# A change to a kernel

A Trainium2 kernel in raw Bass for eight cores. Each change is traced through the code before it is run; then its result is given, and at the end why.

## The inputs

From the reference program:

~~~python
kernel_name = 'mk_flamingo_gated_d1_seqx_r8_2c33f2'
~~~

The reference program's inputs, by name, type and shape, before any split over the cores:

~~~text
x: float32 [128, 64, 128]
ctx_1024: float32 [128, 64, 128]
mask_BxS2_ff1: float32 [128, 64]
g_xattn: float32 [1]
g_ffn: float32 [1]
L0_xattn_wq: float32 [128, 128]
L0_xattn_bq: float32 [128]
L0_xattn_wk: float32 [128, 128]
L0_xattn_bk: float32 [128]
L0_xattn_wv: float32 [128, 128]
L0_xattn_bv: float32 [128]
L0_ffn_gate_w: float32 [16, 128]
L0_ffn_expert_bias: float32 [16]
L0_ffn_w1: float32 [16, 128, 128]
L0_ffn_w2: float32 [16, 128, 128]
L0_ffn_w3: float32 [16, 128, 128]
L0_ffn_sw1: float32 [128, 128]
L0_ffn_sw2: float32 [128, 128]
L0_ffn_sw3: float32 [128, 128]
~~~

## The kernel

This version passes the check below. Parts that the changes do not touch are left out, as marked.

~~~python
from contextlib import ExitStack
import numpy as np
import concourse.bass as bass
from concourse import mybir
F32 = mybir.dt.float32
F32R = mybir.dt.float32r
F16 = mybir.dt.float16
U32 = mybir.dt.uint32
ALU = mybir.AluOpType
ACT = mybir.ActivationFunctionType
AX_X = mybir.AxisListType.X
CORES = 8
BATCH_ALL, SEQ, DIM = 128, 64, 128
HEADS, DH = 16, 8
EXPERTS, TOP_K = 16, 4
BATCH = BATCH_ALL // CORES
TOKENS = BATCH * SEQ
TILES = TOKENS // 128
QT = 256
QB, QTILES = QT // SEQ, QT // 128
QUARTERS = TOKENS // QT
PROJ = ((0, 1), (1, 2), (2, 4))
CHUNKS = ((0, 2), (2, 4))
GROUPS, GH = 4, 4
PAIRS = HEADS // 2
TERMS = 3
SROWS = TERMS * 32 + 2
KROWS = SROWS + 2
VCOLS = 2 * DH + 1
STEPS = EXPERTS + 1
RING = 4
GATE_GROUPS = ((0, 1), (1, 3), (3, 7), (7, 11), (11, EXPERTS))
WARM = 7
SHIFT = 16.0
SHIFT_PAIR = float(np.full(2, SHIFT, np.float16).view(np.float32)[0])
SCALE = float(1.0 / np.sqrt(DH))
EPS = 1e-5
NEVER = 1e30
PIECES = ((0, 3), (3, 8), (8, 13), (13, STEPS))
PACK_A = {"wk3": GROUPS * 96, "bk3": GROUPS, "ident": 128}
PACK_B = {"wq3": GROUPS * 96, "wv": DIM, "bq3": GROUPS, "head": GH, "tanh_in": 2, "bv": DIM, "ebias": EXPERTS,
          "ids": EXPERTS, "gateT": EXPERTS, "wq": DIM, "wk": DIM, "bq": 1, "bk": 1}
def attend(q, fill):
    def ahead(step, quarter, *batches):
        if quarter >= QUARTERS:
            return []
        return [(step, quarter * QB + b) for b in batches] if batches else [(step, quarter)]
# ... lines 48 to 66 left out
def schedule():
    s = [("ln1_stats", 0), ("ln1_scale", 0), ("k_fast", 0), ("xT", 0), ("ln1_stats", 1), ("q_fast", 0), ("diag", 0)]
    s += [("q_slow", 1), ("k_slow", 1), ("q_rest", 1), ("k_rest", 1), ("q_stack", 1), ("k_stack", 1), ("scores", 0)]
    s += [("scores", 1), ("w_high", 0), ("w_rest", 0), ("max", 0), ("max", 1), ("scores", 2), ("scores", 3)]
    s += [("w_high", 1), ("w_rest", 1), ("w_high", 2), ("w_rest", 2), ("k_slow", 2), ("max", 2), ("max", 3)]
    s += [("neg", 0), ("maxT", 0), ("ln1_scale", 1), ("k_rest", 2), ("small", 0), ("v", 0), ("v_sum", 0), ("xT", 1)]
    s += [("q_slow", 2), ("v_split", 0), ("diag", 1), ("q_rest", 2)]
    s += attend(0, {0: [("scores", 4), ("scores", 5), ("max", 4), ("max", 5)],
                    3: [("q_stack", 2), ("k_stack", 2), ("v", 1), ("v_sum", 1)], 5: [("v_split", 1)], 6: [("w2_load", 0)]})
    s += attend(1, {2: [("v", 2)], 3: [("v_sum", 2), ("w2_high", 0), ("v_split", 2), ("ln2_stats", 0), ("w2_high", 1),
                                       ("w2_high", 2)]})
    s += attend(2, {1: [("ln2_stats", 1), ("w2_rest", 0), ("w2_rest", 1), ("w2_rest", 2)],
                    2: [("ln2_scale", 0), ("ln2_scale", 1)],
                    3: [("x2T", 0), ("x2T", 1), ("x2_rest", 0), ("x2_rest", 1)]})
    s += attend(3, {0: [("logits", 0)] + [("router", 0, part) for part in range(6)], 1: [("pv", 10), ("pv", 11)],
                    2: [("w_high", 3), ("gexp", 0), ("silu_table", 0), ("up", 0, 0), ("router", 0, 6), ("router", 0, 7)],
                    3: [("norm", 5), ("up", 0, 1), ("gateT", 0)], 5: [("up", 1, 0)]})
    table = {(0, 0): [("w_rest", 3)], (0, 1): [("w2_high", 3), ("norm", TILES - 1), ("ln2_stats", 2)],
             (0, 2): [("ln2_scale", 2), ("ln2_stats", 3)], (0, 3): [("ln2_scale", 3), ("w2_rest", 3)],
             (0, 4): [("x2T", 2)], (0, 5): [("x2_rest", 2), ("x2T", 3)], (0, 6): [("x2_rest", 3)],
             (0, 8): [("logits", 1), ("router", 1, 0), ("router", 1, 1)], (0, 9): [("router", 1, 2), ("router", 1, 3)],
             (0, 10): [("router", 1, 4)], (0, 11): [("router", 1, 5)],
             (0, 12): [("gexp", 1), ("router", 1, 6), ("router", 1, 7)], (0, 15): [("gateT", 1)],
             (1, 4): [("y", 0)], (1, 6): [("out", 0)]}
    for c in range(len(CHUNKS)):
        for step in range(STEPS):
            s += table.get((c, step), []) + [("ffn", c, step)]
    return s + [("downs", 1), ("y", 1), ("out", 1)]
def after(eng, sem, count):
    if count > 0:
        eng.wait_ge(sem, count)
def build(nc, x, ctxT, mask, pack_a, pack_b, w1T, w2T, w3T, out):
    with ExitStack() as ctx:
        def sb(name, shape, dt=F32):
            return ctx.enter_context(nc.sbuf_tensor(name, shape, dt))
        def sem(name):
            return ctx.enter_context(nc.semaphore(name))
        def sems(name, n):
            return [sem(f"{name}{i}") for i in range(n)]
        x_t = x.rearrange("b s d -> (b s) d").rearrange("(t p) d -> p t d", p=128)
        out_t = out.rearrange("b s d -> (b s) d").rearrange("(t p) d -> p t d", p=128)
        mask_scr = nc.dram_tensor("mask_scr", [2, TOKENS], F16, kind="Internal").ap()
        q_scr, k_scr = (nc.dram_tensor(n, [128, 2, TOKENS], F16, kind="Internal").ap() for n in ("q_scr", "k_scr"))
        gate_scr = nc.dram_tensor("gate_scr", [EXPERTS, TOKENS], F32, kind="Internal").ap()
# ... lines 111 to 125 left out
        bearer = sb("bearer", [128, 1])
        w1_h, w1_l, w3_h, w3_l = (sb(n, [128, STEPS, 128], F32R) for n in ("w1_h", "w1_l", "w3_h", "w3_l"))
        w2_h, w2_l = (sb(n, [128, STEPS, 128], F32R) for n in ("w2_h", "w2_l"))
        x_s, xn, x1 = (sb(n, [128, TILES, DIM]) for n in ("x_s", "xn", "x1"))
# ... lines 130 to 134 left out
        LATE = TOKENS - QT * PROJ[0][1]
# ... lines 136 to 142 left out
        neg_max = sb("neg_max", [128, QUARTERS, 2, QB * GROUPS * 2], F16)
        maxT_s = sb("maxT_s", [2 * QB * GROUPS * 2, QUARTERS, 128], F16)
        probs, probs_h, probs_l = (sb(n, [128, RING, 512], dt)
                                   for n, dt in (("probs", F32), ("probs_h", F16), ("probs_l", F16)))
        prob, prob_h, prob_l = ([m[:, i, :] for i in range(RING)] for m in (probs, probs_h, probs_l))
        inv_sum = sb("inv_sum", [128, TILES, PAIRS, 2])
        x2_h, x2_l = sb("x2_h", [128, TOKENS], F32R), sb("x2_l", [128, TOKENS], F32R)
        lg, biased, chosen, masked, shifted, gexp, gate = (
            sb(n, [128, TILES, EXPERTS]) for n in ("lg", "biased", "chosen", "masked", "shifted", "gexp", "gate"))
        top8, top8_at = sb("top8", [128, TILES, 8]), sb("top8_at", [128, TILES, 8], U32)
        top_at = sb("top_at", [128, TILES, 8])
        hit = sb("hit", [128, TOP_K, TILES, EXPERTS])
        top, gsum, ginv = (sb(n, [128, TILES]) for n in ("top", "gsum", "ginv"))
        gateTr = xnT[0:EXPERTS, :]
        CH = QT * max(b - a for a, b in CHUNKS)
        gated_hid = prob[2:4]
        silu, hid = ([m[:, 2 * i:2 * i + 2, :].rearrange("p r n -> p (r n)").bitcast(F32) for i in range(2)]
                          for m in (probs_l, probs_h))
        u_h, u_l = ([sb(f"{n}{i}", [128, CH], F32R) for i in range(3)] for n in ("u_h", "u_l"))
        gate_b = sb("gate_b", [128, EXPERTS, CH])
        STAGED = 3 * STEPS * 128
        staged = gate_b.rearrange("p e t -> p (e t)")[:, EXPERTS * CH - STAGED:]
        w1_in, w3_in, w2_in = (staged[:, i * STEPS * 128:(i + 1) * STEPS * 128].rearrange("p (e i) -> p e i", i=128)
                               for i in range(3))
        yT = v_s.rearrange("p t d -> p (t d)")[:, 0:CH]
        bank = [ctx.enter_context(nc.psum_tensor(f"bank{i}", [128, 512], F32)) for i in range(8)]
        H1, H3, Y, O, W, M = (0, 1), (2, 4), (3, 5), 4, (5, 6), 7
        K_BANKS = (0, 1, 2, 3)
        Q_BANKS = (4, 5, 6, 0)
        KEY_BANKS = (None, 7, 4)
        V_BANKS = (3, 2, 2)
        X2_BANKS = (2, 7, 5, 6)
        OUT_BANKS = (6, 7)
        def out_bank(t):
            return Y[0] if t % 2 else O
        d_pack_a, d_pack_b, d_mask, d_mask_scr, d_mask_k = (
            sem(n) for n in ("d_pack_a", "d_pack_b", "d_mask", "d_mask_scr", "d_mask_k"))
        d_x, d_ctx, d_out = sems("d_x", len(CHUNKS)), sems("d_ctx", len(PROJ)), sem("d_out")
        d_w1, d_w3, d_w2 = sems("d_w1_", len(PIECES)), sems("d_w3_", len(PIECES)), sem("d_w2")
        d_q_scr, d_q, d_k_scr, d_k = sem("d_q_scr"), sem("d_q"), sem("d_k_scr"), sem("d_k")
        d_max, d_scr = sems("d_max", QUARTERS), sem("d_scr")
        d_gate = sems("d_gate", len(GATE_GROUPS))
        c_tanh, c_mask, c_id16, c_gate, c_bv = (
            sem(f"c_{n}") for n in ("tanh", "mask", "id16", "gate", "bv"))
        z_stack, z_v, z_ones = sem("z_stack"), sem("z_v"), sem("z_ones")
        w_hi, w_lo, w2_hi, w2_lo = (sem(n) for n in ("w_hi", "w_lo", "w2_hi", "w2_lo"))
        ln_stats, ln_mv, ln_ve, ln_rs, ln_neg, ln_shift, ln1_xn, ln2_x2 = (
            sem(f"ln_{n}") for n in ("stats", "mv", "ve", "rs", "neg", "shift", "xn", "x2"))
        z_half, z_warm = sem("z_half"), sem("z_warm")
        xT_t, xT_c = sem("xT_t"), sem("xT_c")
        k3_mm, k3_hi, k3_lo, q3_mm, q3_hi, q3_lo = (
            sem(n) for n in ("k3_mm", "k3_hi", "k3_lo", "q3_mm", "q3_hi", "q3_lo"))
        q_mm, q_hi, q_lo, k_mm, k_hi, k_lo = (sem(n) for n in ("q_mm", "q_hi", "q_lo", "k_mm", "k_hi", "k_lo"))
        v_mm, v_sum, v_hi, v_lo = (sem(n) for n in ("v_mm", "v_sum", "v_hi", "v_lo"))
        q_diagd, s_mm, s_max, s_neg, s_negl, m_t, m_c = (
            sem(f"a_{n}") for n in ("q_diagd", "s_mm", "s_max", "s_neg", "s_negl", "m_t", "m_c"))
        st_mm, p_exp, p_lo, pv_mm, o_inv, o_norm, x1_add = (
            sem(f"a_{n}") for n in ("st_mm", "p_exp", "p_lo", "pv_mm", "o_inv", "o_norm", "x1_add"))
        x2_t, x2_hi, x2_lo, lg_mm, r_chain, r_exp, g_done, g_t, g_c = (
            sem(f"r_{n}") for n in ("x2_t", "x2_hi", "x2_lo", "lg_mm", "chain", "exp", "done", "g_t", "g_c"))
        h1_mm, h3_mm, f_silu, f_hid, f_gated, f_uh, f_ul, w2_mm = (
            sem(f"f_{n}") for n in ("h1_mm", "h3_mm", "silu", "hid", "gated", "uh", "ul", "w2_mm"))
        y_c, y_t, y_out = sem("t_y_c"), sem("t_y_t"), sem("t_y_out")
        STACK = TERMS * 16
        LAST = STEPS * len(CHUNKS) - 1
        ROUTER, ROUTER_EXP = 13, 11
        def tiles(part):
            return range(part[0] * QTILES, part[1] * QTILES)
        def tile_slice(part):
            return slice(part[0] * QTILES, part[1] * QTILES)
        def cols(part):
            return slice(part[0] * QT, part[1] * QT)
        def width(part):
            return QT * (part[1] - part[0])
        def late(part):
            return slice(cols(part).start - width(PROJ[0]), cols(part).stop - width(PROJ[0]))
        def proj_of(q):
            return next(i for i, (a, b) in enumerate(PROJ) if a <= q < b)
        def chunk_of(q):
            return next(i for i, (a, b) in enumerate(CHUNKS) if a <= q < b)
        def expert(f):
            c, s = divmod(f, STEPS)
            return s - 1 if c == 0 else (s + 1) % STEPS - 1
        def gated_ready(eng, f):
            if expert(f) < 0:
                eng.wait_ge(f_hid, f + 1)
            else:
                eng.wait_ge(f_gated, gated(f + 1))
        def probs_done(eng, f):
            if f < 2:
                eng.wait_ge(pv_mm, 2 * TILES - RING + 2 * f + 2)
                eng.wait_ge(p_lo, 2 * TILES - 1 + f)
        def gated(f):
            return sum(expert(i) >= 0 for i in range(f))
        def v_view(m, t, b):
            return m[64 * b:64 * b + 64, t, :, b * VCOLS:b * VCOLS + 2 * DH]
        def v_rows(t, b):
            return v_s[64 * b:64 * b + 64, t, :].rearrange("p t (a d) -> p t a d", a=PAIRS)
        def half_tiles(c, half):
            a = CHUNKS[c][0] * QTILES + half * QTILES
            return slice(a, a + QTILES)
        def diag_slot(q):
            return slice(q % 2 * QB, q % 2 * QB + QB)
        def stack_batches(q):
            return q_stack[0:SROWS, :, q * QT:(q + 1) * QT].rearrange("r g (b n) -> r b g n", n=SEQ)
        def spread_maxima(eng, q):
            eng.wait_ge(m_c, q + 1)
            eng.dma_start(
                q_diag[SROWS:KROWS, diag_slot(q), :, :, :].rearrange("h b g (a j) s -> h (b g a) (j s)", j=2),
                maxT_s[:, q, :]).then_inc(d_max[q], 16)
        block = ctx.enter_context(nc.Block())
        @block.sync
        def _(sp):
            def load_x(i):
                sp.dma_start(x_s[:, tile_slice(CHUNKS[i]), :], x_t[:, tile_slice(CHUNKS[i]), :]).then_inc(d_x[i], 16)
            def load_ctx(i):
                sp.dma_start(ctx_s[:, cols(PROJ[i])], ctxT[:, cols(PROJ[i])]).then_inc(d_ctx[i], 16)
            def load_weights(n):
                a, b = PIECES[n]
                for w_in, w, landed in ((w1_in, w1T, d_w1[n]), (w3_in, w3T, d_w3[n])):
                    sp.dma_start(w_in[:, a:b, :], w.rearrange("p (e i) -> p e i", i=128)[:, a:b, :]).then_inc(landed, 16)
# ... lines 264 to 280 left out
            for step, n, *more in schedule():
                if step in ("q_rest", "k_rest"):
                    done, through, both, scr = (
                        (q_lo, d_q_scr, q_hl, q_scr) if step == "q_rest" else (k_lo, d_k_scr, k_hl, k_scr))
                    sp.wait_ge(done, n)
                    sp.dma_start(scr[:, :, cols(PROJ[n])], both[:, :, late(PROJ[n])]).then_inc(through, 16)
                if step in ("q_stack", "k_stack"):
# ... lines 288 to 300 left out
                if step == "gateT":
# ... lines 302 to 305 left out
                    for experts, landed in zip(GATE_GROUPS, d_gate):
# ... lines 307 to 311 left out
                        if n > 0:
                            sp.wait_ge(f_gated, EXPERTS * (n - 1) + group.stop)
                        sp.dma_start(gate_b[:, group, :], gate_scr[group, at].partition_broadcast(128)).then_inc(landed, 16)
                if step == "out":
                    for half in range(2):
# ... lines 317 to 321 left out
        def _(pe):
            frees = {}
            def take(i, semaphore, count):
                if i in frees:
                    pe.wait_ge(*frees[i])
                frees[i] = (semaphore, count)
                return bank[i]
            def down(f):
                c, s = divmod(f, STEPS)
                w = expert(f) + 1
                if s == 0:
                    take(Y[c], y_c, 2 * c + 2)
                if c == 0 and w in [a for a, _ in PIECES]:
                    pe.wait_ge(w2_lo, [a for a, _ in PIECES].index(w) + 1)
                pe.wait_ge(f_uh, f + 1)
                pe.matmul(bank[Y[c]][:, 0:CH], w2_h[:, w, :], u_h[f % 3][:, :], start=(s == 0), stop=False)
                pe.matmul(bank[Y[c]][:, 0:CH], w2_l[:, w, :], u_h[f % 3][:, :], start=False, stop=False)
                pe.wait_ge(f_ul, f + 1)
                pe.matmul(bank[Y[c]][:, 0:CH], w2_h[:, w, :], u_l[f % 3][:, :], start=False,
                          stop=(s == STEPS - 1)).then_inc(w2_mm, 1)
            taken = []
            def up(f, which):
                c, w = f // STEPS, expert(f) + 1
                at = cols(CHUNKS[c])
                if which == 0:
                    pe.wait_ge(x2_lo, CHUNKS[c][1])
                    if c == 0 and w in [a for a, _ in PIECES]:
                        pe.wait_ge(w_lo, 2 * [a for a, _ in PIECES].index(w) + 2)
                    dst, hi, lo, done = take(H1[f % 2], f_silu, f + 1), w1_h, w1_l, h1_mm
                else:
                    dst, hi, lo, done = take(H3[f % 2], f_hid, f + 1), w3_h, w3_l, h3_mm
                pe.matmul(dst[:, :], hi[:, w, :], x2_h[:, at], start=True, stop=False)
                pe.matmul(dst[:, :], lo[:, w, :], x2_h[:, at], start=False, stop=False)
                pe.matmul(dst[:, :], hi[:, w, :], x2_l[:, at], start=False, stop=True).then_inc(done, 1)
            pe.wait_ge(z_v, 1)
            for _ in range(WARM):
                pe.matmul(bank[M][:, :], v_l[:, 0, 0:4, :].rearrange("p a c -> p (a c)")[:, 0:128],
                          v_l.rearrange("p t a c -> p (t a c)")[:, 0:512], start=True, stop=True)
            for step, n, *more in schedule():
                if step == "k_fast":
                    pe.wait_ge(d_pack_a, 16)
                    pe.wait_ge(d_ctx[0], 16)
                    for g in range(GROUPS):
                        pe.matmul(take(K_BANKS[g], k3_lo, g + 1)[0:96, 0:width(PROJ[0])], wk3[:, 96 * g:96 * g + 96],
                                  ctx_s[:, cols(PROJ[0])], start=True, stop=True).then_inc(k3_mm, 1)
                if step == "q_fast":
                    pe.wait_ge(d_pack_b, 16)
                    pe.wait_ge(xT_c, 1)
                    for g in range(GROUPS):
                        pe.matmul(take(Q_BANKS[g], q3_lo, g + 1)[0:96, 0:width(PROJ[0])], wq3[:, 96 * g:96 * g + 96],
                                  xnT[:, cols(PROJ[0])], start=True, stop=True).then_inc(q3_mm, 1)
                if step == "xT":
                    pe.wait_ge(d_pack_a, 16)
                    pe.wait_ge(ln1_xn, n + 1)
                    dst = take(M, xT_c, n + 1)
                    for i, t in enumerate(tiles(CHUNKS[n])):
                        last = pe.transpose(dst[:, i * 128:(i + 1) * 128], xn[:, t, :], ident)
                    last.then_inc(xT_t, 1)
                if step == "q_slow":
                    pe.wait_ge(xT_c, chunk_of(PROJ[n][0]) + 1)
                    pe.matmul(take(H3[0], q_lo, n)[:, 0:width(PROJ[n])], wq, xnT[:, cols(PROJ[n])],
                              start=True, stop=True).then_inc(q_mm, 1)
                if step == "k_slow":
                    pe.wait_ge(d_ctx[n], 16)
                    pe.matmul(take(KEY_BANKS[n], k_lo, n)[:, 0:width(PROJ[n])], wk, ctx_s[:, cols(PROJ[n])],
                              start=True, stop=True).then_inc(k_mm, 1)
                if step == "v":
                    dst = take(V_BANKS[n], v_sum, n + 1)
                    for i, t in enumerate(tiles(PROJ[n])):
                        last = pe.matmul(dst[:, i * 128:(i + 1) * 128], ctx_s[:, t * 128:(t + 1) * 128], wv,
# ... lines 392 to 458 left out
                if step == "gateT":
                    pe.wait_ge(g_done, n + 1)
                    dst = take(M, g_c, n + 1)
                    for i, t in enumerate(tiles(CHUNKS[n])):
                        last = pe.transpose(dst[0:EXPERTS, i * 128:(i + 1) * 128], gate[:, t, :], ident)
                    last.then_inc(g_t, 1)
                if step == "ffn":
                    s, = more
                    f = STEPS * n + s
                    if (f, 0) not in taken:
                        up(f, 0)
                    if f >= 3 and f < LAST:
                        down(f - 3)
                    if (f, 1) not in taken:
# ... lines 473 to 479 left out
                if step == "out":
                    for half, i in enumerate(OUT_BANKS):
                        pe.wait_ge(y_c, 2 * n + half + 1)
                        dst = take(i, y_out, 2 * n + half + 1)
                        for j in range(QTILES):
                            t = half * QTILES + j
                            last = pe.transpose(dst[:, j * 128:(j + 1) * 128], yT[:, t * 128:(t + 1) * 128], ident)
                        last.then_inc(y_t, 1)
        @block.scalar
        def _(act):
            act.dma_start(pack_a_s[:, :], pack_a).then_inc(d_pack_a, 16)
            act.dma_start(pack_b_s[:, :], pack_b).then_inc(d_pack_b, 16)
            act.wait_ge(z_warm, 1)
            act.activation(warm[:, 1:2], warm[:, 0:1], ACT.Tanh)
            def round_u(f):
                gated_ready(act, f)
                after(act, w2_mm, f - 2)
                act.activation(u_h[f % 3][:, :], gated_hid[f % 2][:, :], ACT.Copy).then_inc(f_uh, 1)
            for step, n, *more in schedule():
                if step == "k_fast":
                    act.wait_ge(d_pack_a, 16)
                    for g in range(GROUPS):
                        act.wait_ge(k3_mm, g + 1)
                        act.activation(k_stack[0:96, g, cols(PROJ[0])], bank[K_BANKS[g]][0:96, 0:width(PROJ[0])],
                                       ACT.Identity, bias=bk3[0:96, g:g + 1]).then_inc(k3_hi, 1)
                if step == "xT":
                    act.wait_ge(xT_t, n + 1)
                    act.activation(xnT[:, cols(CHUNKS[n])], bank[M][:, :], ACT.Copy).then_inc(xT_c, 1)
                if step == "v_split":
                    part = PROJ[n]
                    act.wait_ge(z_v, 2)
                    act.wait_ge(v_sum, n + 1)
                    for b in range(2):
                        last = act.activation(v_view(v_h, tile_slice(part), b), v_rows(tile_slice(part), b), ACT.Copy)
                    last.then_inc(v_hi, 1)
                if step == "q_fast":
                    act.wait_ge(d_pack_b, 16)
                    for g in range(GROUPS):
                        act.wait_ge(q3_mm, g + 1)
                        act.activation(q_stack[0:96, g, cols(PROJ[0])], bank[Q_BANKS[g]][0:96, 0:width(PROJ[0])],
                                       ACT.Identity, bias=bq3[0:96, g:g + 1]).then_inc(q3_hi, 1)
                    act.activation(tanh_s[:, :], tanh_in, ACT.Tanh).then_inc(c_tanh, 1)
                if step == "w_high":
                    at = slice(*PIECES[n])
                    for w_in, hi, landed in ((w1_in, w1_h, d_w1[n]), (w3_in, w3_h, d_w3[n])):
                        act.wait_ge(landed, 16)
                        act.activation(hi[:, at, :], w_in[:, at, :], ACT.Copy).then_inc(w_hi, 1)
                if step == "w2_high":
                    at = slice(*PIECES[n])
                    act.wait_ge(d_w2, 16)
                    act.activation(w2_h[:, at, :], w2_in[:, at, :], ACT.Copy).then_inc(w2_hi, 1)
                if step in ("q_slow", "k_slow"):
                    mm, i, hi, bias, done = (
                        (q_mm, H3[0], q_h, bq, q_hi) if step == "q_slow" else (k_mm, KEY_BANKS[n], k_h, bk, k_hi))
                    act.wait_ge(mm, n)
                    act.activation(hi[:, late(PROJ[n])], bank[i][:, 0:width(PROJ[n])], ACT.Identity,
                                   bias=bias).then_inc(done, 1)
                if step == "maxT":
                    act.wait_ge(m_t, n + 1)
                    act.activation(maxT_s[:, n, :], bank[M][0:64, 0:64].bitcast(F16), ACT.Copy).then_inc(m_c, 1)
                    if n <= 1:
                        spread_maxima(act, n)
                if step == "st":
                    act.wait_ge(st_mm, n + 1)
                    after(act, p_lo, n + 1 - RING)
                    act.activation(prob[n % RING][:, :], bank[H1[n % 2]][:, :], ACT.Exp, scale=SCALE)
                    after(act, pv_mm, n + 1 - RING)
                    act.activation(prob_h[n % RING][:, :], bank[H1[n % 2]][:, :], ACT.Exp, scale=SCALE).then_inc(p_exp, 1)
                if step == "ln2_scale":
                    act.wait_ge(xT_t, chunk_of(n) + 1)
# ... lines 550 to 554 left out
                if step == "x2T":
                    act.wait_ge(x2_t, n + 1)
                    act.activation(x2_h[:, n * QT:(n + 1) * QT], bank[X2_BANKS[n]][:, 0:QT], ACT.Copy).then_inc(x2_hi, 1)
                if step == "gexp":
                    at = tile_slice(CHUNKS[n])
                    act.wait_ge(r_chain, ROUTER * n + ROUTER_EXP)
                    act.activation(gexp[:, at, :], shifted[:, at, :], ACT.Silu if n else ACT.Exp).then_inc(r_exp, 1)
                if step == "gateT":
                    act.wait_ge(g_t, n + 1)
                    act.wait_ge(q3_lo, GROUPS)
                    act.wait_ge(q_mm, len(PROJ) - 1)
                    act.activation(gateTr[:, cols(CHUNKS[n])], bank[M][0:EXPERTS, 0:CH], ACT.Copy).then_inc(g_c, 1)
                if step == "ffn":
                    f = STEPS * n + more[0]
                    probs_done(act, f)
                    act.wait_ge(h1_mm, f + 1)
                    after(act, f_hid, f - 1)
                    act.activation(silu[f % 2][:, :], bank[H1[f % 2]][:, :], ACT.Silu).then_inc(f_silu, 1)
                    if f > 0:
                        round_u(f - 1)
                if step == "downs":
                    round_u(LAST)
                if step == "silu_table":
                    act.activation(warm[:, 1:2], warm[:, 0:1], ACT.Silu)
                if step == "y":
                    act.wait_ge(w2_mm, STEPS * (n + 1))
                    act.wait_ge(c_tanh, 1)
                    act.wait_ge(v_lo, 2 * len(PROJ))
                    for half in range(2):
                        at = slice(half * QT, (half + 1) * QT)
                        after(act, y_t, 2 * (n - 1) + half + 1)
                        act.activation(yT[:, at], bank[Y[n]][:, at], ACT.Copy, scale=tanh_s[:, 1:2]).then_inc(y_c, 1)
        @block.vector
        def _(dve):
# ... lines 589 to 604 left out
            def normalise(part):
                dve.wait_ge(ln_rs, n_ln[0])
                for t in tiles(part):
                    last = dve.tensor_scalar(xn[:, t, :], x_s[:, t, :], mv[:, 0, t, 0:1], rs[:, 0, t:t + 1],
                                             ALU.subtract, ALU.mult)
                last.then_inc(ln1_xn, 1)
            n_chain = [0]
            def router(c, part):
                ts, nt = tile_slice(CHUNKS[c]), len(tiles(CHUNKS[c]))
                def link(ins):
                    ins.then_inc(r_chain, 1)
                    n_chain[0] += 1
                    dve.wait_ge(r_chain, n_chain[0])
                def over_tokens(a):
                    return a.unsqueeze(1).to_broadcast([128, nt, EXPERTS])
                def over_experts(a):
                    return a.unsqueeze(2).to_broadcast([128, nt, EXPERTS])
# ... lines 622 to 627 left out
                elif part == 1:
# ... lines 629 to 631 left out
                    link(last)
                elif part == 2:
                    dve.memset(bearer[:, 0:1], 0.0)
                    for t in tiles(CHUNKS[c]):
                        last = dve.max_index(top8_at[:, t, :], top8[:, t, :], biased[:, t, :])
                    link(last)
                    link(dve.tensor_copy(top_at[:, ts, :], top8_at[:, ts, :]))
                elif part == 3:
                    for j in range(TOP_K):
                        last = dve.tensor_tensor(hit[:, j, ts, :], over_tokens(ids), over_experts(top_at[:, ts, j]),
                                                 ALU.is_equal)
                    link(last)
                elif part == 4:
                    link(dve.tensor_reduce(chosen[:, ts, :], hit[:, :, ts, :].rearrange("p j t e -> p t e j"),
                                           AX_X, ALU.add))
                    link(dve.tensor_scalar(masked[:, ts, :], chosen[:, ts, :], -1.0, NEVER, ALU.add, ALU.mult))
                elif part == 5:
                    link(dve.tensor_tensor(masked[:, ts, :], masked[:, ts, :], lg[:, ts, :], ALU.add))
                    link(dve.tensor_reduce(top[:, ts], masked[:, ts, :], AX_X, ALU.max))
                    link(dve.scalar_tensor_tensor(shifted[:, ts, :], masked[:, ts, :], -1.0 if c else 0.0,
                                                  over_experts(top[:, ts]), ALU.add, ALU.subtract))
                elif part == 6:
                    dve.wait_ge(r_exp, c + 1)
                    if c > 0:
                        link(dve.tensor_tensor(masked[:, ts, :], shifted[:, ts, :], gexp[:, ts, :], ALU.subtract))
                        link(dve.reciprocal(masked[:, ts, :], masked[:, ts, :]))
                        link(dve.tensor_tensor(gexp[:, ts, :], gexp[:, ts, :], masked[:, ts, :], ALU.mult))
                elif part == 7:
                    link(dve.tensor_reduce(gsum[:, ts], gexp[:, ts, :], AX_X, ALU.add))
                    link(dve.reciprocal(ginv[:, ts], gsum[:, ts]))
                    dve.tensor_tensor(gate[:, ts, :], gexp[:, ts, :], over_experts(ginv[:, ts]), ALU.mult).then_inc(g_done, 1)
            def rest_u(f):
                dve.wait_ge(f_uh, f + 1)
                dve.tensor_tensor(u_l[f % 3][:, :], gated_hid[f % 2][:, :], u_h[f % 3][:, :].bitcast(F32),
                                  ALU.subtract).then_inc(f_ul, 1)
            for step, n, *more in schedule():
                if step == "k_fast":
                    dve.wait_ge(d_mask, 16)
                    dve.tensor_scalar(mask_s[:, :], mask_s[:, :], -1.0, 10000.0 / SCALE / SHIFT, ALU.add,
                                      ALU.mult).then_inc(c_mask, 1)
                    dve.wait_ge(c_mask, 1)
                    dve.tensor_copy(mask_h[:, :], mask_s[:, :]).then_inc(c_mask, 1)
                    dve.wait_ge(c_mask, 2)
                    dve.tensor_tensor(mask_l[:, :], mask_s[:, :], mask_h[:, :], ALU.subtract).then_inc(c_mask, 1)
                    dve.wait_ge(d_pack_a, 16)
                    for g in range(GROUPS):
                        at = k_stack[32:64, g, cols(PROJ[0])]
                        dve.wait_ge(k3_hi, g + 1)
                        dve.scalar_tensor_tensor(at, bank[K_BANKS[g]][32:64, 0:width(PROJ[0])], bk3[32:64, g:g + 1], at,
                                                 ALU.add, ALU.subtract).then_inc(k3_lo, 1)
                if step == "ln1_stats":
# ... lines 683 to 691 left out
                if step == "v_sum":
# ... lines 693 to 695 left out
                    dve.scalar_tensor_tensor(
                        v_s[:, tile_slice(part), :], bank[V_BANKS[n]][:, 0:width(part)].rearrange("p (t d) -> p t d", d=DIM),
                        tanh_s[:, 0:1], bv_s[:, :].unsqueeze(1).to_broadcast([128, len(tiles(part)), DIM]),
                        ALU.mult, ALU.add).then_inc(v_sum, 1)
                if step == "q_fast":
                    dve.wait_ge(d_pack_b, 16)
# ... lines 702 to 706 left out
                if step in ("q_rest", "k_rest"):
# ... lines 708 to 711 left out
                    dve.scalar_tensor_tensor(lo[:, at], bank[i][:, 0:width(PROJ[n])], bias, hi[:, at], ALU.add,
                                             ALU.subtract).then_inc(done, 1)
                if step == "diag":
                    if n < PROJ[0][1]:
# ... lines 716 to 724 left out
                if step == "small":
# ... lines 726 to 735 left out
                    dve.wait_ge(c_tanh, 1)
                    dve.tensor_scalar(bv_s[:, :], bv, tanh_s[:, 0:1], None, ALU.mult).then_inc(c_bv, 1)
                if step == "max":
                    dve.wait_ge(s_mm, n + 1)
                    dve.tensor_reduce(row_max[:, n, :, :], bank[W[n % 2]].rearrange("p (g a n) -> p g a n", g=GROUPS, a=2),
                                      AX_X, ALU.max).then_inc(s_max, 1)
                if step == "neg":
                    rows = row_max[:, n * QB:(n + 1) * QB, :, :].rearrange("p b g a -> p (b g a)")
                    dve.wait_ge(s_max, QB * (n + 1))
                    dve.tensor_scalar(neg_max[:, n, 0, :], rows, -1.0 / SHIFT, None, ALU.mult).then_inc(s_neg, 1)
                    dve.wait_ge(s_neg, n + 1)
                    dve.scalar_tensor_tensor(neg_max[:, n, 1, :], rows, -1.0 / SHIFT, neg_max[:, n, 0, :],
                                             ALU.mult, ALU.subtract).then_inc(s_negl, 1)
                if step == "norm":
                    o = bank[out_bank(n)][:, 0:PAIRS * 2 * VCOLS].rearrange("p (a b c) -> p a b c", a=PAIRS, b=2)
                    dve.wait_ge(pv_mm, 2 * n + 2)
                    dve.reciprocal(inv_sum[:, n, :, :], o[:, :, :, 2 * DH]).then_inc(o_inv, 1)
                    dve.wait_ge(o_inv, n + 1)
                    for j in range(2):
                        rows = slice(64 * j, 64 * j + 64)
                        for b in range(2):
                            dst = att[64 * b:64 * b + 64, n, :].rearrange("p (a j d) -> p a j d", a=PAIRS, j=2)
                            last = dve.tensor_tensor(
                                dst[:, :, j, :], o[rows, :, b, j * DH:(j + 1) * DH],
                                inv_sum[rows, n, :, b].unsqueeze(2).to_broadcast([64, PAIRS, DH]), ALU.mult)
                    last.then_inc(o_norm, 1)
                if step == "ln2_stats":
                    dve.wait_ge(x1_add, QTILES * (n + 1))
                    statistics(1, (n, n + 1), x1)
                    ts = tile_slice((n, n + 1))
                    dve.tensor_scalar(neg_mean[:, ts], mv[:, 1, ts, 0], -1.0, None, ALU.mult).then_inc(ln_neg, 1)
                if step == "x2_rest":
                    dve.wait_ge(x2_hi, n + 1)
                    at = slice(n * QT, (n + 1) * QT)
                    dve.tensor_tensor(x2_l[:, at], bank[X2_BANKS[n]][:, 0:QT], x2_h[:, at].bitcast(F32), ALU.subtract).then_inc(x2_lo, 1)
                if step == "router":
                    router(n, more[0])
                if step == "ffn":
                    s, = more
                    f = STEPS * n + s
                    probs_done(dve, f)
                    dve.wait_ge(h3_mm, f + 1)
                    dve.wait_ge(f_silu, f + 1)
                    if expert(f) < 0:
                        after(dve, f_ul, f - 1)
                        dst = gated_hid[f % 2]
                    else:
                        after(dve, f_gated, gated(f - 1))
                        dst = hid[f % 2]
                    dve.tensor_tensor(dst[:, :], silu[f % 2][:, :], bank[H3[f % 2]][:, :], ALU.mult).then_inc(f_hid, 1)
                    if f > 0:
                        rest_u(f - 1)
                if step == "downs":
                    rest_u(LAST)
                if step == "out":
                    for half, i in enumerate(OUT_BANKS):
                        at = half_tiles(n, half)
                        dve.wait_ge(y_t, 2 * n + half + 1)
                        dve.tensor_tensor(out_s[:, at, :], bank[i][:, 0:QT].rearrange("p (t d) -> p t d", d=DIM),
                                          x1[:, at, :], ALU.add).then_inc(y_out, 1)
        @block.gpsimd
        def _(pool):
            for m in (v_l, v_h):
                pool.memset(m.rearrange("p t a c -> p (t a c)").bitcast(F32), 0.0).then_inc(z_v, 1)
            pool.memset(mhalf[:, :], -0.5).then_inc(z_half, 1)
            pool.wait_ge(z_half, 1)
            n_ln = [0]
            def inverse_deviation(which, part):
                ts = tile_slice(part)
                n_ln[0] += 1
                pool.wait_ge(ln_ve, n_ln[0])
                pool.tensor_tensor(rs[:, which, ts], ve[:, which, ts], mhalf[:, 0:len(tiles(part))],
                                   ALU.pow).then_inc(ln_rs, 1)
            for step, n, *more in schedule():
                if step == "ln1_stats":
                    inverse_deviation(0, CHUNKS[n])
                if step == "ln2_stats":
                    inverse_deviation(1, (n, n + 1))
                    ts = tile_slice((n, n + 1))
                    pool.wait_ge(ln_rs, n_ln[0])
                    pool.wait_ge(ln_neg, n + 1)
                    pool.tensor_tensor(shift[:, ts], neg_mean[:, ts], rs[:, 1, ts], ALU.mult).then_inc(ln_shift, 1)
                if step == "xT" and n == 0:
                    pool.wait_ge(d_pack_a, 16)
                    pool.tensor_copy(id16[:, :], ident).then_inc(c_id16, 1)
                    pool.wait_ge(c_id16, 1)
                    for i, m in enumerate((q_stack, k_stack)):
                        pool.memset(m[TERMS * 32:KROWS, :, :].rearrange("r g t -> r (g t)").bitcast(F32),
                                    SHIFT_PAIR).then_inc(z_stack, 1)
                        pool.wait_ge(z_stack, i + 1)
                if step == "v_split":
                    at = tile_slice(PROJ[n])
                    pool.wait_ge(v_hi, n + 1)
                    for b in range(2):
                        pool.tensor_tensor(v_view(v_l, at, b), v_rows(at, b), v_view(v_h, at, b),
                                           ALU.subtract).then_inc(v_lo, 1)
                        pool.wait_ge(v_lo, 2 * n + b + 1)
                if step == "w_rest":
                    at = slice(*PIECES[n])
                    for i, (w_in, hi, lo) in enumerate(((w1_in, w1_h, w1_l), (w3_in, w3_h, w3_l))):
                        pool.wait_ge(w_hi, 2 * n + i + 1)
                        pool.tensor_tensor(lo[:, at, :], w_in[:, at, :], hi[:, at, :].bitcast(F32),
                                           ALU.subtract).then_inc(w_lo, 1)
                if step == "st":
                    pool.wait_ge(p_exp, n + 1)
                    after(pool, pv_mm, n + 1 - RING)
                    pool.tensor_tensor(prob_l[n % RING][:, :], prob[n % RING][:, :], prob_h[n % RING][:, :],
                                       ALU.subtract).then_inc(p_lo, 1)
                if step == "norm":
                    pool.wait_ge(o_norm, n + 1)
                    pool.tensor_tensor(x1[:, n, :], x_s[:, n, :], att[:, n, :], ALU.add).then_inc(x1_add, 1)
                if step == "ffn" and expert(STEPS * n + more[0]) >= 0:
                    f = STEPS * n + more[0]
                    e = expert(f)
                    for experts, landed in zip(GATE_GROUPS, d_gate):
                        if e == experts[0]:
                            pool.wait_ge(landed, 16 * (n + 1))
                    probs_done(pool, f)
                    pool.wait_ge(f_hid, f + 1)
                    after(pool, f_ul, f - 1)
                    pool.tensor_tensor(gated_hid[f % 2][:, :], hid[f % 2][:, :], gate_b[:, e, :], ALU.mult).then_inc(f_gated, 1)
def kernel(x, ctx_1024, mask_BxS2_ff1, g_xattn, g_ffn, L0_xattn_wq, L0_xattn_bq, L0_xattn_wk, L0_xattn_bk,
           L0_xattn_wv, L0_xattn_bv, L0_ffn_gate_w, L0_ffn_expert_bias, L0_ffn_w1, L0_ffn_w2, L0_ffn_w3,
           L0_ffn_sw1, L0_ffn_sw2, L0_ffn_sw3):
    import concourse.bacc as bacc
    from concourse.bass_utils import run_bass_kernel_spmd
    def turned(w, shared_w):
        w = np.concatenate([np.asarray(shared_w)[None], np.asarray(w)], 0)
        return w.transpose(2, 0, 1).reshape(w.shape[2], -1)
    def threefold(a):
        a = np.asarray(a).reshape(-1, GROUPS, 1, 32)
        return np.broadcast_to(a, (a.shape[0], GROUPS, TERMS, 32)).reshape(a.shape[0], -1)
    def spread(a):
        a = np.asarray(a).reshape(1, -1)
        return np.broadcast_to(a, (128, a.shape[1]))
    def padded(a):
        return np.concatenate([a, np.zeros((128 - a.shape[0], a.shape[1]), np.float32)], 0)
    rows = np.arange(SROWS)
    head_rows = np.where(rows[:, None] < 32 * TERMS, rows[:, None] % 32 // DH == np.arange(GH), True)
    parts = {
        "ident": np.eye(128, dtype=np.float32),
        "wk3": threefold(np.asarray(L0_xattn_wk).T), "wq3": threefold(np.asarray(L0_xattn_wq).T),
        "bk3": padded(threefold(np.asarray(L0_xattn_bk)[None]).reshape(GROUPS, -1).T),
        "bq3": padded(threefold(np.asarray(L0_xattn_bq)[None]).reshape(GROUPS, -1).T),
        "wq": np.asarray(L0_xattn_wq).T, "wk": np.asarray(L0_xattn_wk).T, "wv": np.asarray(L0_xattn_wv).T,
        "bq": np.asarray(L0_xattn_bq).reshape(DIM, 1), "bk": np.asarray(L0_xattn_bk).reshape(DIM, 1),
        "bv": spread(L0_xattn_bv), "ebias": spread(L0_ffn_expert_bias),
        "tanh_in": np.concatenate([spread(g_xattn), spread(g_ffn)], 1),
        "head": padded(head_rows.astype(np.float32)), "ids": spread(np.arange(EXPERTS, dtype=np.float32)),
        "gateT": np.asarray(L0_ffn_gate_w).T,
    }
    shared = {
        "pack_a": np.concatenate([parts[n] for n in PACK_A], 1),
        "pack_b": np.concatenate([parts[n] for n in PACK_B], 1),
        "w1T": turned(L0_ffn_w1, L0_ffn_sw1), "w2T": turned(L0_ffn_w2, L0_ffn_sw2),
        "w3T": turned(L0_ffn_w3, L0_ffn_sw3),
    }
    x, ctx_1024, mask = (np.asarray(a) for a in (x, ctx_1024, mask_BxS2_ff1))
    feeds = []
    for c in range(CORES):
        mine = slice(c * BATCH, (c + 1) * BATCH)
        own = {"x": x[mine], "ctxT": ctx_1024[mine].reshape(TOKENS, DIM).T, "mask": mask[mine]}
        feeds.append({name: np.ascontiguousarray(a) for name, a in {**own, **shared}.items()})
    nc = bacc.Bacc("TRN2", target_bir_lowering=False, num_devices=1)
    args = {name: nc.dram_tensor(f"in_{name}", a.shape, mybir.dt.from_np(a.dtype), kind="ExternalInput").ap()
            for name, a in feeds[0].items()}
    out = nc.dram_tensor("out_dram", (BATCH, SEQ, DIM), F32, kind="ExternalOutput").ap()
    build(nc, out=out, **args)
    arrays = [{f"in_{name}": a for name, a in f.items()} for f in feeds]
    r = run_bass_kernel_spmd(nc, arrays, core_ids=list(range(CORES)))
    return np.concatenate([r.results[c]["out_dram"] for c in range(CORES)], axis=0)
~~~

## The check

Each version is built for the chip and then run in the instruction-level simulator with its race detector on. The run must end, and the outputs must be finite and agree with the reference within bounds. A version can fail by a data race, a semaphore race, a deadlock, NaN or inf, wrong values, a read of memory that it has not written, or a refusal by the build. The simulator fills memory that was never written with NaN and refuses most reads of bytes that still belong to an earlier tile. The race detector takes semaphore waits and drains, with what follows from them, as order. Queue order serves between TensorE's matmuls and transposes, except in the row-tile case below; on another engine it does not order a compute instruction's write after an earlier compute instruction's read, whatever the distance. It also counts as data races, when nothing orders them, two engines on one PSUM bank and 32-partition quadrant, reads included; two matmuls from different row tiles of one tiling mode into one bank and quadrant; and two Pool instructions in which different Q7 cores both read or both write the same 16 partitions, the cores being counted from each operand's start partition. A wait on an engine's compute instruction covers its earlier compute instructions. Most reads of SBUF or PSUM bytes last written under another tensor's name are refused, padding included.

## Change 1, to the kernel above

~~~diff
--- before.py
+++ after.py
@@ -155,8 +155,7 @@
         top, gsum, ginv = (sb(n, [128, TILES]) for n in ("top", "gsum", "ginv"))
         gateTr = xnT[0:EXPERTS, :]
         CH = QT * max(b - a for a, b in CHUNKS)
-        gated_hid = prob[2:4]
-        silu, hid = ([m[:, 2 * i:2 * i + 2, :].rearrange("p r n -> p (r n)").bitcast(F32) for i in range(2)]
+        silu, gated = ([m[:, 2 * i:2 * i + 2, :].rearrange("p r n -> p (r n)").bitcast(F32) for i in range(2)]
                           for m in (probs_l, probs_h))
         u_h, u_l = ([sb(f"{n}{i}", [128, CH], F32R) for i in range(3)] for n in ("u_h", "u_l"))
         gate_b = sb("gate_b", [128, EXPERTS, CH])
@@ -166,13 +165,13 @@
                                for i in range(3))
         yT = v_s.rearrange("p t d -> p (t d)")[:, 0:CH]
         bank = [ctx.enter_context(nc.psum_tensor(f"bank{i}", [128, 512], F32)) for i in range(8)]
-        H1, H3, Y, O, W, M = (0, 1), (2, 4), (3, 5), 4, (5, 6), 7
+        H1, H3, Y, O, W, M = (0, 1), (2, 4, 6), (3, 5), 4, (5, 6), 7
         K_BANKS = (0, 1, 2, 3)
         Q_BANKS = (4, 5, 6, 0)
         KEY_BANKS = (None, 7, 4)
         V_BANKS = (3, 2, 2)
-        X2_BANKS = (2, 7, 5, 6)
-        OUT_BANKS = (6, 7)
+        X2_BANKS = (2, 7, 5, 7)
+        OUT_BANKS = (3, 7)
         def out_bank(t):
             return Y[0] if t % 2 else O
         d_pack_a, d_pack_b, d_mask, d_mask_scr, d_mask_k = (
@@ -200,8 +199,8 @@
             sem(f"a_{n}") for n in ("st_mm", "p_exp", "p_lo", "pv_mm", "o_inv", "o_norm", "x1_add"))
         x2_t, x2_hi, x2_lo, lg_mm, r_chain, r_exp, g_done, g_t, g_c = (
             sem(f"r_{n}") for n in ("x2_t", "x2_hi", "x2_lo", "lg_mm", "chain", "exp", "done", "g_t", "g_c"))
-        h1_mm, h3_mm, f_silu, f_hid, f_gated, f_uh, f_ul, w2_mm = (
-            sem(f"f_{n}") for n in ("h1_mm", "h3_mm", "silu", "hid", "gated", "uh", "ul", "w2_mm"))
+        h1_mm, h3_mm, f_silu, f_gated, f_u, f_uh, f_ul, w2_mm = (
+            sem(f"f_{n}") for n in ("h1_mm", "h3_mm", "silu", "gated", "u", "uh", "ul", "w2_mm"))
         y_c, y_t, y_out = sem("t_y_c"), sem("t_y_t"), sem("t_y_out")
         STACK = TERMS * 16
         LAST = STEPS * len(CHUNKS) - 1
@@ -223,16 +222,11 @@
         def expert(f):
             c, s = divmod(f, STEPS)
             return s - 1 if c == 0 else (s + 1) % STEPS - 1
-        def gated_ready(eng, f):
-            if expert(f) < 0:
-                eng.wait_ge(f_hid, f + 1)
-            else:
-                eng.wait_ge(f_gated, gated(f + 1))
         def probs_done(eng, f):
             if f < 2:
                 eng.wait_ge(pv_mm, 2 * TILES - RING + 2 * f + 2)
                 eng.wait_ge(p_lo, 2 * TILES - 1 + f)
-        def gated(f):
+        def gates(f):
             return sum(expert(i) >= 0 for i in range(f))
         def v_view(m, t, b):
             return m[64 * b:64 * b + 64, t, :, b * VCOLS:b * VCOLS + 2 * DH]
@@ -349,7 +343,7 @@
                         pe.wait_ge(w_lo, 2 * [a for a, _ in PIECES].index(w) + 2)
                     dst, hi, lo, done = take(H1[f % 2], f_silu, f + 1), w1_h, w1_l, h1_mm
                 else:
-                    dst, hi, lo, done = take(H3[f % 2], f_hid, f + 1), w3_h, w3_l, h3_mm
+                    dst, hi, lo, done = take(H3[f % 3], f_ul, f + 1), w3_h, w3_l, h3_mm
                 pe.matmul(dst[:, :], hi[:, w, :], x2_h[:, at], start=True, stop=False)
                 pe.matmul(dst[:, :], lo[:, w, :], x2_h[:, at], start=False, stop=False)
                 pe.matmul(dst[:, :], hi[:, w, :], x2_l[:, at], start=False, stop=True).then_inc(done, 1)
@@ -492,9 +486,9 @@
             act.wait_ge(z_warm, 1)
             act.activation(warm[:, 1:2], warm[:, 0:1], ACT.Tanh)
             def round_u(f):
-                gated_ready(act, f)
+                act.wait_ge(f_u, f + 1)
                 after(act, w2_mm, f - 2)
-                act.activation(u_h[f % 3][:, :], gated_hid[f % 2][:, :], ACT.Copy).then_inc(f_uh, 1)
+                act.activation(u_h[f % 3][:, :], bank[H3[f % 3]][:, :], ACT.Copy).then_inc(f_uh, 1)
             for step, n, *more in schedule():
                 if step == "k_fast":
                     act.wait_ge(d_pack_a, 16)
@@ -568,7 +562,10 @@
                     f = STEPS * n + more[0]
                     probs_done(act, f)
                     act.wait_ge(h1_mm, f + 1)
-                    after(act, f_hid, f - 1)
+                    if f > 1 and expert(f - 2) < 0:
+                        act.wait_ge(f_u, f - 1)
+                    elif f > 1:
+                        act.wait_ge(f_gated, gates(f - 1))
                     act.activation(silu[f % 2][:, :], bank[H1[f % 2]][:, :], ACT.Silu).then_inc(f_silu, 1)
                     if f > 0:
                         round_u(f - 1)
@@ -662,7 +659,7 @@
                     dve.tensor_tensor(gate[:, ts, :], gexp[:, ts, :], over_experts(ginv[:, ts]), ALU.mult).then_inc(g_done, 1)
             def rest_u(f):
                 dve.wait_ge(f_uh, f + 1)
-                dve.tensor_tensor(u_l[f % 3][:, :], gated_hid[f % 2][:, :], u_h[f % 3][:, :].bitcast(F32),
+                dve.tensor_tensor(u_l[f % 3][:, :], bank[H3[f % 3]][:, :], u_h[f % 3][:, :].bitcast(F32),
                                   ALU.subtract).then_inc(f_ul, 1)
             for step, n, *more in schedule():
                 if step == "k_fast":
@@ -773,18 +770,15 @@
                 if step == "ffn":
                     s, = more
                     f = STEPS * n + s
-                    probs_done(dve, f)
-                    dve.wait_ge(h3_mm, f + 1)
-                    dve.wait_ge(f_silu, f + 1)
-                    if expert(f) < 0:
-                        after(dve, f_ul, f - 1)
-                        dst = gated_hid[f % 2]
-                    else:
-                        after(dve, f_gated, gated(f - 1))
-                        dst = hid[f % 2]
-                    dve.tensor_tensor(dst[:, :], silu[f % 2][:, :], bank[H3[f % 2]][:, :], ALU.mult).then_inc(f_hid, 1)
                     if f > 0:
                         rest_u(f - 1)
+                    dve.wait_ge(h3_mm, f + 1)
+                    if expert(f) < 0:
+                        dve.wait_ge(f_silu, f + 1)
+                    else:
+                        dve.wait_ge(f_gated, gates(f + 1))
+                    h3 = bank[H3[f % 3]][:, :]
+                    dve.tensor_tensor(h3, (silu if expert(f) < 0 else gated)[f % 2][:, :], h3, ALU.mult).then_inc(f_u, 1)
                 if step == "downs":
                     rest_u(LAST)
                 if step == "out":
@@ -851,9 +845,9 @@
                         if e == experts[0]:
                             pool.wait_ge(landed, 16 * (n + 1))
                     probs_done(pool, f)
-                    pool.wait_ge(f_hid, f + 1)
-                    after(pool, f_ul, f - 1)
-                    pool.tensor_tensor(gated_hid[f % 2][:, :], hid[f % 2][:, :], gate_b[:, e, :], ALU.mult).then_inc(f_gated, 1)
+                    pool.wait_ge(f_silu, f + 1)
+                    after(pool, f_u, f - 1)
+                    pool.tensor_tensor(gated[f % 2][:, :], silu[f % 2][:, :], gate_b[:, e, :], ALU.mult).then_inc(f_gated, 1)
 def kernel(x, ctx_1024, mask_BxS2_ff1, g_xattn, g_ffn, L0_xattn_wq, L0_xattn_bq, L0_xattn_wk, L0_xattn_bk,
            L0_xattn_wv, L0_xattn_bv, L0_ffn_gate_w, L0_ffn_expert_bias, L0_ffn_w1, L0_ffn_w2, L0_ffn_w3,
            L0_ffn_sw1, L0_ffn_sw2, L0_ffn_sw3):
~~~

### Trace

1. Hunks, in order.
   - `gated_hid = prob[2:4]` goes. `hid` (over `probs_h`) becomes `gated`; `silu` stays over `probs_l`.
   - `H3` becomes (2, 4, 6), `X2_BANKS` (2, 7, 5, 7), `OUT_BANKS` (3, 7).
   - `f_hid` goes and `f_u` comes; `gated_ready` goes; the counter `gated` becomes `gates`.
   - PE `up`: the H3 bank is indexed by f % 3 and released by `f_ul`.
   - ACT `round_u`: waits `f_u`, reads the H3 bank. ACT `ffn`: new waits before `silu` is overwritten.
   - DVE `rest_u`: reads the H3 bank. DVE `ffn`: `rest_u(f-1)` moves first, then an in-place multiply in the bank; `probs_done(dve, f)` goes.
   - Pool `ffn`: waits `f_silu` and `f_u`, multiplies `silu` by `gate_b` into `gated`.

2. Operand rules. The multiply takes SBUF `silu` or `gated` and PSUM `h3`, and writes `h3` as fp32. The Trainium skill's PSUM page allows VectorE one tensor input from PSUM and 4-byte writes to it. `rest_u` has PSUM and SBUF `u_h`. `round_u` is ScalarE reading PSUM. Pool touches only `silu`, `gate_b` and `gated`, all SBUF. Every operand is [128, 512]; each `silu`/`gated` view is 2*512 fp16 = 512 fp32 = CH. All legal.

3. Does the engine-written product disturb a later matmul? The next group in that bank begins `start=True` and overwrites, so the has_written bits, which VectorE does not change, do not matter.

4. H3 bank rotation. f=0: bank 2, f=1: 4, f=2: 6, f=3: 2 again.
   - `take(H3[f % 3], f_ul, f + 1)` at f=3 waits `f_ul >= 1`, which `rest_u(0)` increments. That instruction waited `f_uh >= 1` (the ACT read), which waited `f_u >= 1` (the multiply). The PE write is therefore behind all three users.
   - Middle, f=20 (bank 6): waits `f_ul >= 18`, from f=17. Last, f=33 (bank 2): waits `f_ul >= 31`, from f=30.
   - Within one f the order PE, DVE, ACT, DVE is chained by `h3_mm`, `f_u`, `f_uh`, so no two engines meet in one bank.
   - `rest_u` after the multiply on DVE is a same-engine read after write; the chain through `f_uh` orders it.

5. First trip of bank 6. Earlier printed users are Q and the scores in `W[1]`, read by `max`. All printed PE users go through `take`, and `x2T` 3 has left bank 6. Bank 4 at f=1 is held for attention tile 6, which `norm` reads. The PE `pv` lines are left out and unchanged.

6. Bank 7 for `x2T` 3 at (0,5). Printed neighbours are `gateT` 0 in the attention of quarter 3, released by `g_c`, and `gateT` 1 at (0,15). ACT fills `x2_h` and DVE subtracts after `x2_hi`, both through `X2_BANKS[n]`. The PE x2T lines are left out. The `logits` bank is not printed either, so it cannot be judged.

7. Bank 3 for `out`. `down` at s=0, c=0 records frees[3] = (`y_c`, 2). `out` 0 at f=23 waits `y_c >= 1`, then `take` waits `y_c >= 2`, so both ACT halves have been read. `out` 1 waits `y_out >= 1` for bank 3 and `>= 2` for bank 7. Chunk 1 accumulates in bank 5, which `x2T` 2 used before. Does any H3 bank meet Y or OUT? {2,4,6} against {3,5,7}: none.

8. `silu[f % 2]`. At f=2, `expert(0) < 0`, so ACT waits `f_u >= 1`: DVE has read it. At f=3, ACT waits `gates(2)` = 1, the Pool read at f=1. At f=33 it waits `gates(32)` = 31, the Pool multiply of f=31. Each count names the reader of the same half. DVE reads `silu` directly at f=0 and at f=33 (c=1, s=16 gives -1), behind `f_silu`.

9. `gated[f % 2]`. Pool at f=3 waits `f_u >= 2`, the DVE read at f=1. At f=32 it waits `f_u >= 31`, from f=30. DVE waits `gates(f + 1)`: f=1 gives 1, f=20 gives 20, f=32 gives 32. Pool's counts match, since f=0 and f=33 give no increment.

10. Aliases with attention. `silu[0]` covers `prob_l` slots 0 and 1, last units 12 and 13: `probs_done` at f=0 asks `pv_mm >= 14` and `p_lo >= 15`. `silu[1]` at f=1 asks 16 and 16. `gated[1]` is first written by Pool at f=1 behind the same 16 and 16; `gated[0]` at f=2 follows on Pool's queue after those waits. Pool's `st` had already waited for ACT's writes with `p_exp`. DVE no longer writes any probability buffer, so the removed `probs_done(dve, f)` guarded nothing that remains. The views are bitcasts of the same named tensors, and every half is written in full before it is read.

11. Does putting `rest_u(f-1)` first make a cycle? At f it needs `f_uh >= f`: ACT finishes `silu(f)`, then `round_u(f-1)`. That needs `f_u >= f` (DVE's previous step) and `w2_mm >= f-3`, meaning `down(f-4)`, issued in PE's step f-1. `down(f-4)` needs `f_ul >= f-3`, given in DVE's step f-3. `silu(f)` needs `h1_mm >= f+1` and Pool's or DVE's f-2. At f=1 PE issued `up(1,0)` before FFN step 0. Everything points backwards.

12. Inserted steps. `router(1,6)` on DVE before f=12 waits `r_exp`, given by ACT's `gexp` 1 before its own f=12; ACT's f=11 needs only `f_u >= 11`, from DVE's f=10. `out` on DVE before f=23 waits PE transposes issued after PE's f=22, which needs `f_ul >= 20`. ACT's `y` 0 before f=21 needs `w2_mm >= 17`, from `down(16)` in PE's f=19. For `logits` 1 before f=8, PE's f=7 needs only `f_ul >= 5`. No cycle on printed lines.

13. `u_h` and `u_l` reuse. `round_u(f)` waits `w2_mm >= f-2`, so `down(f-3)` is done; `rest_u(f)` follows through `f_uh`. In the tail, `rest_u(LAST)` and `round_u(LAST)` read bank 2, which nothing takes afterwards. The PE tail lines are left out.

14. Remaining semaphores. `f_u` has DVE as sole incrementer, `f_gated` has Pool. SP's reload of `gate_b` waits `f_gated >= group.stop`, still the number of Pool reads of `gate_b`. No printed line names `f_hid`, `gated_hid` or the old function.

15. Numerically, (silu*gate)*h3 replaces (silu*h3)*gate in fp32, a rounding-level reordering, and the hi/lo split works on the same product.

16. No fault found. The riskiest access is PE overwriting an H3 bank that ACT and DVE read late; `take(H3[f % 3], f_ul, f + 1)` closes it. The residual doubt is the unseen `logits` and tail code. The forecast is a pass.

Verdict before the run: it passes the check (chance of passing: 88 in 100).

### Result

The version passed the check. It also gave the right result on a Trainium2 chip.

## Why change 1 passed

A near version deadlocked:

~~~text
DeadlockException: Deadlock detected!
simulate(): machine quiescent with 11 timeline(s) still parked — deadlock:
  Core 0: PE waits for DVE, DVE waits for PE.
  Core 0: PE is stuck at I-882 (Matmult, kernel.py:347): r_x2_lo (Sem190) is 3 and must be >= 4. DVE I-2082 (TensorTensor, kernel.py:767) would add 1, but comes 2 instructions after I-2079, where DVE is stuck.
  Core 0: DVE is stuck at I-2079 (EventSemaphore, just before kernel.py:781): f_h3_mm (Sem198) is 5 and must be >= 6. PE I-884 (Matmult, kernel.py:349) would add 1, but comes 2 instructions after I-882, where PE is stuck; 28 more instructions would add to it.
[cut]
~~~

From that version to this one:

~~~diff
--- before.py
+++ after.py
@@ -171,5 +171,5 @@
         KEY_BANKS = (None, 7, 4)
         V_BANKS = (3, 2, 2)
-        X2_BANKS = (2, 7, 5, 6)
+        X2_BANKS = (2, 7, 5, 7)
         OUT_BANKS = (3, 7)
         def out_bank(t):
~~~

The fragile place was the third H3 bank. `H3` now includes 6, and f=5 takes that bank (5 % 3 = 2). `("x2T", 3)` stands just before FFN step 5, and `("x2_rest", 3)` only before step 6. If `x2T` 3 used bank 6, `up(5, 1)` would have to wait for `r_x2_lo` to reach 4. DVE adds that count after the step 5 multiply, which itself waits for `h3_mm` 6 from `up(5, 1)`.

The near version, with `X2_BANKS = (2, 7, 5, 6)`, stopped exactly so. PE was stuck with `r_x2_lo` at 3, needing 4; DVE was stuck with `f_h3_mm` at 5, needing 6.

`X2_BANKS = (2, 7, 5, 7)` breaks the cycle. `up(5, 1)` then finds bank 6 released by f=2 and waits `f_ul >= 3`, which `rest_u(2)` gives in DVE's step 3. The next printed user of bank 7 is `gateT` 1, before step 15, long after `x2_rest` 3. The kernel before the change kept `x2T` 3 in bank 6 safely because its `H3` was (2, 4).

The rule comes from the code and the message: queues are in order, and `take` makes PE wait for the previous user's release. The PE lines of `x2T` are left out; the message shows their release semaphore.

The trace in hindsight. The forecast was right. Step 4's bank rotation and release counts carried it, but the decisive hazard was not traced: step 5 notes that `x2T` 3 "has left bank 6" without asking what staying would do, and step 11 considers no `x2_lo` wait.

Step 12 is false twice. "ACT's f=11 needs only `f_u >= 11`": it also waits `h1_mm >= 12`, `f_gated >= 9` and `w2_mm >= 8`. "PE's f=7 needs only `f_ul >= 5`": it also waits `f_silu >= 6` and `f_uh >= 5`. Neither makes a cycle.

Steps 5, 6 and 13 rested in part on left-out PE lines; the pass settles the doubts over `logits` and the tail for the simulator, and the correct chip result supports it there.

To carry over. When a PSUM rotation gains a bank, list every other user of that bank near the rotation's first trips, and check that each release is issued on its engine's queue before anything that waits for the rotation's next matmul.
